# A change to a kernel

A Trainium2 kernel in raw Bass. Each change is traced through the code before it is run; then its result is given, and at the end why.

## The inputs

From the reference program:

~~~python
kernel_name = 'mk_adj_ffn_d1_adj_r2_300630'
_drawn_inputs = setup_inputs
def setup_inputs(seed: int=0):
    np.random.seed(seed)
    _w = jnp.asarray
    def _rec_inputs():
        import jax
        import jax.numpy as jnp
        _gk = jax.random.key(seed)
        x = -0.0002928 + 1 * jax.random.normal(jax.random.fold_in(_gk, 1), (64, 128, 128), jnp.float32)
        _a = jax.random.bernoulli(jax.random.fold_in(_gk, 2), 0.0625, (64, 128, 128))
        adj = _a.astype(jnp.int32)
        return (x, adj)
    x, adj = _rec_inputs()
    def _L0_gnn_setup():
        import jax, jax.numpy as jnp
        import numpy as np
        NEG_INF = -9000000000000000.0
        ALPHA = 0.2
        key = jax.random.key(seed)
        k1, k2, k3, k4 = jax.random.split(key, 4)
        B, N, Fin, Fout = (8, 1024, 128, 128)
        h = jax.random.normal(k1, (B, N, Fin), dtype=jnp.float32)
        adj = jax.random.randint(k2, (B, N, N), 0, 2, dtype=jnp.int32)
        W = jax.random.normal(k3, (Fin, Fout), dtype=jnp.float32) * 0.05
        a = jax.random.normal(k4, (2 * Fout, 1), dtype=jnp.float32) * 0.05
        return {'h': h, 'adj': adj, 'W': W, 'a': a}
    _L0_gnn_all = _L0_gnn_setup()
    _L0_gnn_in = {k: v for k, v in _L0_gnn_all.items() if k in ('W', 'a')}
    del _L0_gnn_all
    def _L0_ffn_setup():
        import jax, jax.numpy as jnp
        import numpy as np
        B, T, D, H, E = (16, 2048, 128, 256, 8)
        key = jax.random.key(seed)
        ks = jax.random.split(key, 5)
        x = jax.random.normal(ks[0], (B, T, D), dtype=jnp.float32)
        gate_w = jax.random.normal(ks[1], (D, E), dtype=jnp.float32) * 0.02
        gate_b = jnp.zeros((E,), dtype=jnp.float32)
        W1 = jax.random.normal(ks[2], (E, D, H), dtype=jnp.float32) * 0.02
        b1 = jnp.zeros((E, H), dtype=jnp.float32)
        W2 = jax.random.normal(ks[3], (E, H, D), dtype=jnp.float32) * 0.02
        b2 = jnp.zeros((E, D), dtype=jnp.float32)
        return {'x': x, 'gate_w': gate_w, 'gate_b': gate_b, 'W1': W1, 'b1': b1, 'W2': W2, 'b2': b2}
    _L0_ffn_all = _L0_ffn_setup()
    _L0_ffn_in = {k: v for k, v in _L0_ffn_all.items() if k in ('gate_w', 'gate_b', 'W1', 'b1', 'W2', 'b2')}
    del _L0_ffn_all
    return {'x': x, 'adj': adj, 'L0_gnn_W': _L0_gnn_in['W'], 'L0_gnn_a': _L0_gnn_in['a'], 'L0_ffn_gate_w': _L0_ffn_in['gate_w'], 'L0_ffn_gate_b': _L0_ffn_in['gate_b'], 'L0_ffn_W1': _L0_ffn_in['W1'], 'L0_ffn_b1': _L0_ffn_in['b1'], 'L0_ffn_W2': _L0_ffn_in['W2'], 'L0_ffn_b2': _L0_ffn_in['b2']}
def setup_inputs(seed=0):
    import zlib
    import numpy as np
    out = dict(_drawn_inputs(seed))
    spreads = {'L0_ffn_gate_b': (0.0, 0.49), 'L0_ffn_b1': (0.0, 0.8), 'L0_ffn_b2': (0.0, 0.365)}
    factors = {'L0_ffn_gate_w': 2.783, 'L0_ffn_W1': 6.515, 'L0_ffn_W2': 5.918}
    for name, (base, spread) in spreads.items():
        noise = np.random.default_rng([zlib.crc32(name.encode()), seed]).standard_normal(out[name].shape)
        drawn = base * np.exp(spread * noise) if base else spread * noise
        out[name] = jnp.asarray(drawn.astype(out[name].dtype))
    for name, factor in factors.items():
        out[name] = (out[name] * factor).astype(out[name].dtype)
    return out
~~~

## The kernel

This version passes the check below. Parts that the changes do not touch are left out, as marked.

~~~python
from contextlib import ExitStack
import concourse.bass as bass
from concourse import mybir
F32 = mybir.dt.float32
F32R = mybir.dt.float32r
BF16 = mybir.dt.bfloat16
I32 = mybir.dt.int32
ALU = mybir.AluOpType
ACT = mybir.ActivationFunctionType
AX_X = mybir.AxisListType.X
P = 128
GB = 8
E = 8
HC = 2
NC = E * (E - 1) // 2
REGION = 64 * P
NT = 64
NU = 2 * NT + NC - 1
LATE = NC
UP = 160
AHEAD = 6
WORDS = UP // 2
WE = P + 8 + 2 + 8
WK = P + 8 + 2
SHIFT, RSTD, CW, TOK = P, P + 1, P + 2, P + 2 + E
ROW = TOK + 1
ROW_STEP = 144
B1 = HC * P
W2C = B1 + HC
B2C = W2C + HC * P
WCOLS = B2C + P
XR = 24
WR = 8
HR = 4
XN = 4
ABSENT = -1000.0
TF = 128
FIELD = TF * E
WORD_MAX = ((E - 1) * TF + NT) * FIELD + NT * E + E - 1
HALF_MASK = -(2.0 ** 52)
SLOPE = 0.2
XB = 5
WB = 3
BOUNDED = "a word of the table holds two tiles (0 to 64) and two experts (0 to 7), a field each"
EPS = 1e-5
def build(nc, x, adj, W, a, gate_w, gate_b, W1, b1, W2, b2, out, sorted_rows):
    NG = x.shape[0] // GB
    N_GRAPHS = x.shape[0]
    x_v = x.rearrange("(i g) n d -> i n g d", g=GB)
    adj_v = adj.rearrange("(i g) n m -> i n g m", g=GB)
    out_v = out.rearrange("g n d -> (g n) d")
    with ExitStack() as ctx:
        def sb(name, shape, dt=F32):
            return ctx.enter_context(nc.sbuf_tensor(name, shape, dt))
        def sem(name):
            return ctx.enter_context(nc.semaphore(name))
        wh_ps = ctx.enter_context(nc.psum_tensor("wh_ps", [P, 3, 512], F32))
        at_ps = ctx.enter_context(nc.psum_tensor("at_ps", [P, 3, 512], F32))
        q_ps = ctx.enter_context(nc.psum_tensor("q_ps", [P, 1024], F32))
        ident = sb("ident", [P, P])
        mask_diag = sb("mask_diag", [P, P], BF16)
        mask_rows = sb("mask_rows", [32, P], BF16)
        ones_bf = sb("ones_bf", [P, 512], BF16)
        earlier = sb("earlier", [P, P], BF16)
        selector_raw = sb("selector_raw", [32, 2 * GB, P])
        selector = sb("selector", [32, 2 * GB, P], F32R)
        place_i = sb("place_i", [P, E], I32)
        place = sb("place", [P, E])
        class_i = sb("class_i", [P, NC], I32)
        class_no = sb("class_no", [P, NC])
        region_i = sb("region_i", [P, NC], I32)
        region = sb("region", [P, NC])
        first_i = sb("first_i", [P, NC], I32)
        pair = sb("pair", [P, 2, NC])
        expert_no = sb("expert_no", [P, E])
        member = sb("member", [P, 2, E, NC])
        lower = sb("lower", [P, E, E])
        slot_i = sb("slot_i", [P, NT], I32)
        slot_no = sb("slot_no", [P, NT])
        unit_i = sb("unit_i", [P, UP], I32)
        unit_no = sb("unit_no", [P, UP])
        value_cols = sb("value_cols", [P, 2, E + 1], BF16)
        part_i = sb("part_i", [P, 1], I32)
        part = sb("part", [P, 1])
        minus_half = sb("minus_half", [P, 2 * GB])
        half_col = sb("half_col", [P, 1])
        centre = sb("centre", [P, P])
        w_raw = sb("w_raw", [P, P])
        wT = sb("wT", [P, P])
        gate_raw = sb("gate_raw", [P, E])
        gate_a = sb("gate_a", [P, E + 2])
        w_ext = sb("w_ext", [P, WE])
        gb_row = sb("gb_row", [P, E])
        b1_rows = sb("b1_rows", [E * HC, P])
        b2_raw = sb("b2_raw", [65, E, P])
        b2_part = sb("b2_part", [65, E, P], BF16)
        b2_rest = sb("b2_rest", [65, E, P])
        experts = sb("experts", [P, E, WCOLS])
        unit_w = sb("unit_w", [P, WR, W2C])
        xnT = sb("xnT", [P, NT + 1, P])
        xin = xnT[:, 1:1 + XB * GB, :].rearrange("n (b g) d -> n b g d", g=GB)
        adj_sb = sb("adj_sb", [P, 2, GB * P], I32)
        mask = sb("mask", [P, 2, GB * P], BF16)
        bn = sb("bn", [P, 2 * GB, 6])
        stat = sb("stat", [P, 6, 2 * GB])
        minus_mean = sb("minus_mean", [P, GB, 2])
        rstd = sb("rstd", [P, 2, 2 * GB])
        bn_start = sb("bn_start", [P, 4, GB, 6])
        stat_start = sb("stat_start", [P, 5, GB])
        rstd_start = sb("rstd_start", [P, 4, GB])
        xT = sb("xT", [P, GB, P])
        wh = sb("wh", [P, WB, GB, WK + 1])
        x_gate = sb("x_gate", [P, N_GRAPHS, E])
        s_cols = sb("s_cols", [P, 2, 2, GB], F32R)
        s_rows = sb("s_rows", [32, P], F32R)
        scores = sb("scores", [P, GB * P])
        lrelu = sb("lrelu", [P, GB * P])
        less_max = sb("less_max", [P, GB])
        probs = sb("probs", [P, GB, P])
        probsT = sb("probsT", [P, GB, P])
        rowinv = sb("rowinv", [P, GB])
        rows = sb("rows", [P, N_GRAPHS + 1, ROW_STEP])
        logits = sb("logits", [P, N_GRAPHS, E])
        r_exp = sb("r_exp", [P, GB, E])
        key = sb("key", [P, GB, E])
        top = sb("top", [P, GB, E])
        key2 = sb("key2", [P, GB, E])
        top2 = sb("top2", [P, GB, E])
        weight = sb("weight", [P, GB, E])
        small = sb("small", [P, 16, GB])
        chosen = sb("chosen", [P, GB + 1, NC], BF16)
        rank = sb("rank", [P, 2, GB + 1, NC])
        slot = sb("slot", [P, GB, NC])
        pos_f = sb("pos_f", [P, GB])
        pos = sb("pos", [P, N_GRAPHS], I32)
        count = sb("count", [P, NC])
        cum = sb("cum", [P, 2, NC])
        before = sb("before", [P, NC])
        skip = sb("skip", [P, NC])
        passed = sb("passed", [P, 16, NC])
        row_f = sb("row_f", [P, 16])
        row_of = sb("row_of", [P, NT], I32)
        bounds = sb("bounds", [P, 2])
        until = sb("until", [P, NC])
        here = sb("here", [P, NC])
        here_e = sb("here_e", [P, E, NC])
        used = sb("used", [P, E])
        used_before = sb("used_before", [P, E, E])
        place_in = sb("place_in", [P, E])
        used_total = sb("used_total", [P, 1], BF16)
        unit_at = sb("unit_at", [P, E])
        units = sb("units", [P, E, UP], BF16)
        odd_units = sb("odd_units", [1, WORDS])
        table = sb("table", [1, WORDS], I32)
        xn = sb("xn", [P, XN, P])
        hid = sb("hid", [P, HR, HC, P])
        consts = sem("consts")
        x_loaded = [sem(f"x_loaded{k}") for k in range(XB)]
        adj_loaded = [sem(f"adj_loaded{k}") for k in range(2)]
        gnn_loaded = sem("gnn_loaded")
        gb_loaded = sem("gb_loaded")
        experts_loaded = sem("experts_loaded")
        b2_loaded = sem("b2_loaded")
        centre_ready = sem("centre_ready")
        filled = sem("filled")
        setup_pe = sem("setup_pe")
        setup_act = sem("setup_act")
        b2_step = sem("b2_step")
        start_step = sem("start_step")
        ln_step = sem("ln_step")
        rstd_start_ready = sem("rstd_start_ready")
        rstd_ready = sem("rstd_ready")
        mask_ready = sem("mask_ready")
        xT_done = sem("xT_done")
        xT_ready = sem("xT_ready")
        wh_done = sem("wh_done")
        wh_ready = sem("wh_ready")
        split_step = sem("split_step")
        s_done = sem("s_done")
        s_ready = sem("s_ready")
        scores_done = sem("scores_done")
        scores_copied = sem("scores_copied")
        lrelu_ready = sem("lrelu_ready")
        max_ready = sem("max_ready")
        exp_ready = sem("exp_ready")
        probsT_done = sem("probsT_done")
        probsT_ready = sem("probsT_ready")
        attn_done = sem("attn_done")
# ... lines 189 to 203 left out
        xn_ready = sem("xn_ready")
        xnT_done = sem("xnT_done")
        xnT_ready = sem("xnT_ready")
        weights_ready = sem("weights_ready")
        up_done = sem("up_done")
        hid_ready = sem("hid_ready")
        down_done = sem("down_done")
        o_added = sem("o_added")
        o_stored = sem("o_stored")
        LS = 4
        LN = 4
        RT = 20
        PL = 3
        def bank(ps, g):
            return ps[:, g // 3, :], g % 3
        def expert_in(word, k):
            return within(word >> 17 if k == 0 else word & (E - 1), E - 1)
        def tile_times(word, k, size):
            if k == 0:
                return within((word & ((TF - 1) * FIELD)) // 64 * (size * 64 // FIELD), NT * size)
            return within((word & ((TF - 1) * E)) * (size // E), NT * size)
        def of_unit(ps, n, width):
            return ps[:, n // 2 % 3, n % 2 * width:(n % 2 + 1) * width]
        def pair_end(n):
            return min(n // 2 * 2 + 2, NU)
        def within(value, most):
            return nc.s_assert_within(value, 0, most, skip_runtime_bounds_check_because=BOUNDED)
        block = ctx.enter_context(nc.Block())
        @block.sync
        def _(sp):
            def load_x(g):
                if g >= XB:
                    sp.wait_ge(x1_ready, g - XB + 1)
                sp.dma_start(xin[:, g % XB, :, :], x_v[g]).then_inc(x_loaded[g % XB], 16)
            def load_adj(g):
                if g >= 2:
                    sp.wait_ge(mask_ready, g - 1)
                sp.dma_start(adj_sb[:, g % 2, :].rearrange("n (g m) -> n g m", g=GB), adj_v[g])\
                    .then_inc(adj_loaded[g % 2], 16)
            load_x(0)
            sp.dma_start(w_raw[:, :], W).then_inc(gnn_loaded, 16)
            sp.dma_start(gate_raw[:, :], gate_w).then_inc(gnn_loaded, 16)
            sp.dma_start(gate_a[:, E:E + 1], a[0:P, :]).then_inc(gnn_loaded, 16)
            sp.dma_start(gate_a[:, E + 1:E + 2], a[P:2 * P, :]).then_inc(gnn_loaded, 16)
            sp.dma_start(b1_rows[:, :], b1.rearrange("e (c p) -> (e c) p", c=HC)).then_inc(gnn_loaded, 16)
            load_adj(0)
            load_x(1)
            load_adj(1)
            load_x(2)
            sp.dma_start(gb_row[:, :], gate_b.rearrange("(o e) -> o e", o=1).broadcast_to([P, E])).then_inc(gb_loaded, 16)
            sp.dma_start(experts[:, :, 0:B1], W1.rearrange("e d h -> d e h")).then_inc(experts_loaded, 16)
            w2_v = W2.rearrange("e (c p) d -> c p e d", c=HC)
            for c in range(HC):
                sp.dma_start(experts[:, :, W2C + c * P:W2C + (c + 1) * P], w2_v[c]).then_inc(experts_loaded, 16)
            b2_v = b2.rearrange("(o e) d -> o e d", o=1)
            sp.wait_ge(filled, 2)
            for k in range(3):
                sp.dma_start(b2_raw[32 * k:32 * k + 1, :, :], b2_v).then_inc(b2_loaded, 16)
            load_x(3)
            load_x(4)
            for g in range(2, NG):
                load_adj(g)
                if g + 3 < NG:
                    load_x(g + 3)
            sp.wait_ge(o_stored, 16 * NT)
        @block.gpsimd
        def _(pool):
            def rstd_of_start(g):
                pool.wait_ge(start_step, LS * g + LS)
                nc.gpsimd.tensor_tensor(rstd_start[:, g, :], stat_start[:, 4, :], minus_half[:, 0:GB], ALU.pow)\
                    .then_inc(rstd_start_ready, 1)
# ... lines 275 to 297 left out
            nc.gpsimd.iota(part_i[:, :], pattern=[[0, 1]], base=0, channel_multiplier=1)
            nc.gpsimd.iota(slot_i[:, :], pattern=[[P, NT]], base=0, channel_multiplier=1)
            nc.gpsimd.iota(unit_i[:, :], pattern=[[1, UP]], base=int(ABSENT), channel_multiplier=0)
            for hi in range(2, E + 1):
# ... lines 302 to 315 left out
            def sort_rows(first, last):
                for t in range(first, last):
                    nc.gpsimd.indirect_dma_start(
                        out=sorted_rows, out_offset=bass.IndirectOffsetOnAxis(ap=pos[:, t:t + 1], axis=0),
                        in_=rows[:, t + 1, 0:ROW], in_offset=None).then_inc(rows_sorted, 16)
            def rstd_of(i):
                w = GB if i + 4 >= NG else 2 * GB
                pool.wait_ge(ln_step, LN * i + LN)
                if i >= 2:
                    pool.wait_ge(wh_ready, min(i + 3, NG))
                nc.gpsimd.tensor_tensor(rstd[:, i % 2, 0:w], stat[:, 5, 0:w], minus_half[:, 0:w], ALU.pow)\
                    .then_inc(rstd_ready, 1)
# ... lines 328 to 347 left out
            def store_tile(q):
                pool.wait_ge(o_added, min(2 * q + LATE + 1, NU))
                nc.gpsimd.indirect_dma_start(
                    out=out_v, out_offset=bass.IndirectOffsetOnAxis(ap=rows[:, q + 1, TOK:TOK + 1].bitcast(I32), axis=0),
                    in_=rows[:, q + 1, 0:P], in_offset=None).then_inc(o_stored, 16)
            pool.wait_ge(rows_sorted, 16 * N_GRAPHS)
            first_store = 22
            stored = 0
            for q in range(NT):
                load_tile(q)
                if q >= first_store and (q - first_store) % 2 == 1:
                    store_tile(stored)
                    stored += 1
            for q in range(stored, NT):
                store_tile(q)
        @block.scalar
        def _(act):
            def make_mask(g):
                act.wait_ge(adj_loaded[g % 2], 16 * (g // 2) + 16)
                if g >= 2:
                    act.wait_ge(scores_done, 2 * (g - 1))
                nc.scalar.activation(mask[:, g % 2, :], adj_sb[:, g % 2, :], ACT.Sign, bias=half_col[:, :], scale=-1.0)\
                    .then_inc(mask_ready, 1)
            def copy_xT(g, h):
                act.wait_ge(xT_done, 2 * g + h + 1)
                if g >= 1:
                    act.wait_ge(wh_done, g)
                nc.scalar.activation(xT[:, 4 * h:4 * h + 4, :].rearrange("d g n -> d (g n)"), q_ps[:, h * 512:(h + 1) * 512],
                                     ACT.Copy).then_inc(xT_ready, 1)
# ... lines 377 to 396 left out
            def copy_s(g):
                act.wait_ge(s_done, g + 1)
                if g >= 1:
                    act.wait_ge(scores_done, 2 * g)
                nc.scalar.activation(s_rows[:, :], q_ps[0:32, 0:P], ACT.Copy).then_inc(s_ready, 1)
            def copy_scores(g, h):
                act.wait_ge(scores_done, 2 * g + h + 1)
                if g >= 1:
                    act.wait_ge(lrelu_ready, 2 * (g - 1) + h + 1)
                nc.scalar.activation(scores[:, h * 512:(h + 1) * 512], q_ps[:, h * 512:(h + 1) * 512], ACT.Copy)\
                    .then_inc(scores_copied, 1)
# ... lines 408 to 417 left out
            def copy_probsT(g, h):
                act.wait_ge(probsT_done, 2 * g + h + 1)
                if g >= 1 and h == 0:
                    act.wait_ge(attn_done, 3 * g)
                nc.scalar.activation(probsT[:, 4 * h:4 * h + 4, :].rearrange("m g n -> m (g n)"),
                                     q_ps[:, h * 512:(h + 1) * 512], ACT.Copy).then_inc(probsT_ready, 1)
            def exp_router(g):
                act.wait_ge(router_step, RT * g + 5)
                nc.scalar.activation(r_exp[:, :, :], logits[:, g * GB:(g + 1) * GB, :], ACT.Exp).then_inc(router_exp, 1)
            def copy_rank(g):
                act.wait_ge(rank_done, g + 1)
                if g >= 2:
                    act.wait_ge(place_step, PL * (g - 1))
                nc.scalar.activation(rank[:, g % 2, :, :].rearrange("n g c -> n (g c)"), q_ps[:, 0:(GB + 1) * NC], ACT.Copy)\
                    .then_inc(rank_ready, 1)
# ... lines 433 to 452 left out
            for i in range(NG):
                if 1 <= i and i + 1 < NG:
                    copy_s(i + 1)
                exp(i)
                if 1 <= i and i + 1 < NG:
                    copy_scores(i + 1, 0)
                    copy_scores(i + 1, 1)
# ... lines 460 to 482 left out
            def gelu(n):
                act.wait_ge(up_done, pair_end(n))
                if n >= HR:
                    act.wait_ge(down_done, n - HR + 1)
                for c in range(HC):
                    last = nc.scalar.activation(hid[:, n % HR, c, :], of_unit(wh_ps, n, HC * P)[:, c * P:(c + 1) * P], ACT.Gelu,
                                                bias=unit_w[:, n % WR, B1 + c:B1 + c + 1])
                last.then_inc(hid_ready, 1)
            def normalise(q):
                act.wait_ge(tile_loaded[q % XR], 16 * (q // XR) + 16)
                if q >= XN:
                    act.wait_ge(xnT_done, q - XN + 1)
                t = rows[:, q + 1, :]
                nc.scalar.activation(xn[:, q % XN, :], t[:, 0:P], ACT.Identity, bias=t[:, SHIFT:SHIFT + 1],
                                     scale=t[:, RSTD:RSTD + 1]).then_inc(xn_ready, 1)
            def copy_xnT(q):
                act.wait_ge(xnT_done, q + 1)
                nc.scalar.activation(xnT[:, q + 1, :], q_ps[:, (q % 2) * 512:(q % 2) * 512 + P], ACT.Copy)\
                    .then_inc(xnT_ready, 1)
            for q in range(5):
                normalise(q)
                if q >= 2:
                    copy_xnT(q - 2)
            for n in range(NU):
                gelu(n)
                if n % 2 == 1:
                    if n // 2 + 3 < NT:
                        copy_xnT(n // 2 + 3)
                    if n // 2 + 5 < NT:
                        normalise(n // 2 + 5)
        @block.vector
        def _(dve):
# ... lines 515 to 542 left out
            def leaky(g, h):
                cols = slice(h * 512, (h + 1) * 512)
                dve.wait_ge(scores_copied, 2 * g + h + 1)
                if g >= 1:
                    dve.wait_ge(exp_ready, 2 * (g - 1) + h + 1)
                nc.vector.scalar_tensor_tensor(out=lrelu[:, cols], in0=scores[:, cols], scalar=SLOPE, in1=scores[:, cols],
                                               op0=ALU.mult, op1=ALU.max).then_inc(lrelu_ready, 1)
            def row_max(g, h):
                dve.wait_ge(lrelu_ready, 2 * g + h + 1)
                nc.vector.tensor_reduce(less_max[:, 4 * h:4 * h + 4],
                                        lrelu[:, h * 512:(h + 1) * 512].rearrange("n (g m) -> n g m", g=4), AX_X, ALU.max,
                                        negate=True).then_inc(max_ready, 1)
            def softmax_shift(g):
                leaky(g, 0)
                leaky(g, 1)
                row_max(g, 0)
                row_max(g, 1)
            def row_sums(g, b):
                n = 3 if b < 2 else 2
                dve.wait_ge(attn_done, 3 * g + b + 1)
                nc.vector.reciprocal(rowinv[:, 3 * b:3 * b + n],
                                     at_ps[:, b, 0:n * (WK + 1)].rearrange("n (k c) -> n k c", k=n)[:, :, WK])\
                    .then_inc(rowinv_ready, 1)
# ... lines 566 to 583 left out
            def of_x1(i, k):
                if k == 0:
                    dve.wait_ge(x1_ready, i + 1)
                last = nc.vector.bn_stats(bn[:, k, :], rows[:, 1 + i * GB + k, 0:P])
                if k == GB - 1 and i + 4 >= NG:
                    last.then_inc(ln_step, 1)
            def of_x(i, k):
                g = i + 4
                if k == 0:
                    dve.wait_ge(x_loaded[g % XB], 16 * (g // XB) + 16)
                last = nc.vector.bn_stats(bn[:, GB + k, :], xin[:, g % XB, k, :])
                if k == GB - 1:
                    last.then_inc(ln_step, 1)
# ... lines 597 to 616 left out
            def over_e(t):
                return t[:, :, None].broadcast_to([P, GB, E])
            def of(t, g):
                return t[:, g * GB:(g + 1) * GB]
            def step(g, n):
                dve.wait_ge(router_step, RT * g + n)
# ... lines 623 to 629 left out
            def gate_scale(g):
                step(g, 1)
                nc.vector.tensor_tensor(of(logits, g), of(logits, g), over_e(rstd[:, g % 2, 0:GB]), ALU.mult)\
                    .then_inc(router_step, 1)
            def gate_bias(g):
                step(g, 2)
                nc.vector.tensor_tensor(of(logits, g), of(logits, g), gb_row[:, None, :].broadcast_to([P, GB, E]), ALU.add)\
                    .then_inc(router_step, 1)
            def gate_max(g):
                step(g, 3)
                nc.vector.tensor_reduce(m1, of(logits, g), AX_X, ALU.max).then_inc(router_step, 1)
            def gate_shift(g):
                step(g, 4)
                nc.vector.tensor_tensor(of(logits, g), of(logits, g), over_e(m1), ALU.subtract).then_inc(router_step, 1)
            def first_keys(g):
                step(g, 5)
                nc.vector.scalar_tensor_tensor(out=kk, in0=of(logits, g), scalar=0.0, in1=places, op0=ALU.is_ge, op1=ALU.mult)\
                    .then_inc(router_step, 1)
            def first_place(g):
                step(g, 6)
                nc.vector.tensor_reduce(k1, kk, AX_X, ALU.max).then_inc(router_step, 1)
            def first_is(g):
                step(g, 7)
                nc.vector.tensor_tensor(tt, places, over_e(k1), ALU.is_equal).then_inc(router_step, 1)
            def exp_total(g):
                dve.wait_ge(router_exp, g + 1)
                nc.vector.tensor_reduce(total, ex, AX_X, ALU.add).then_inc(router_step, 1)
            def others(g):
                step(g, 9)
                nc.vector.scalar_tensor_tensor(out=kk, in0=tt, scalar=-2.0, in1=ex, op0=ALU.mult, op1=ALU.add)
                nc.vector.reciprocal(p1, total).then_inc(router_step, 1)
            def second_max(g):
                step(g, 10)
                nc.vector.tensor_reduce(e2, kk, AX_X, ALU.max).then_inc(router_step, 1)
            def second_is(g):
                step(g, 11)
                nc.vector.tensor_tensor(kk2, kk, over_e(e2), ALU.is_ge).then_inc(router_step, 1)
            def second_keys(g):
                step(g, 12)
                nc.vector.tensor_tensor(kk2, kk2, places, ALU.mult)
                nc.vector.tensor_tensor(ww, ex, over_e(p1), ALU.mult).then_inc(router_step, 1)
            def second_place(g):
                step(g, 13)
                nc.vector.tensor_reduce(k2, kk2, AX_X, ALU.max).then_inc(router_step, 1)
            def pair_order(g):
                step(g, 14)
                nc.vector.tensor_tensor(hi, k1, k2, ALU.max)
                nc.vector.tensor_tensor(lo, k1, k2, ALU.min)
                nc.vector.tensor_tensor(tt2, places, over_e(k2), ALU.is_equal).then_inc(router_step, 1)
            def pair_sides(g):
                step(g, 15)
                nc.vector.scalar_tensor_tensor(out=tri, in0=hi, scalar=-3.0, in1=hi, op0=ALU.add, op1=ALU.mult)
                nc.vector.tensor_tensor(tt2, tt2, tt, ALU.add).then_inc(router_step, 1)
            def pair_class(g):
                step(g, 16)
                nc.vector.scalar_tensor_tensor(out=cls, in0=tri, scalar=0.5, in1=lo, op0=ALU.mult, op1=ALU.add)\
                    .then_inc(router_step, 1)
                nc.vector.tensor_tensor(rows[:, 1 + g * GB:1 + (g + 1) * GB, CW:CW + E], tt2, ww, ALU.mult)\
                    .then_inc(router_step, 1)
            def pair_chosen(g):
                step(g, 18)
                nc.vector.tensor_tensor(chosen[:, 0:GB, :], class_no[:, None, :].broadcast_to([P, GB, NC]),
                                        cls[:, :, None].broadcast_to([P, GB, NC]), ALU.is_equal).then_inc(router_step, 2)
            def slots(g):
                dve.wait_ge(rank_ready, g + 1)
                nc.vector.tensor_tensor(slot[:, :, :], rank[:, g % 2, 0:GB, :], chosen[:, 0:GB, :], ALU.mult)\
                    .then_inc(place_step, 1)
            def sum_slots(g):
                dve.wait_ge(place_step, PL * g + 1)
                nc.vector.tensor_reduce(pos_f[:, :], slot[:, :, :], AX_X, ALU.add).then_inc(place_step, 1)
            def store_slots(g):
                dve.wait_ge(place_step, PL * g + 2)
                nc.vector.tensor_copy(pos[:, g * GB:(g + 1) * GB], pos_f[:, :]).then_inc(place_step, 1)
# ... lines 703 to 776 left out
            for i in range(NG):
                if i == 0:
                    for b in range(3):
                        row_sums(0, b)
                        for k in range(3 * b, min(3 * b + 3, GB)):
                            x1(0, k)
                    gates(0)
# ... lines 784 to 787 left out
                    for k in range(GB):
                        of_x1(0, k)
                    for k in range(GB):
                        of_x(0, k)
                    norms(0)
                    split_s(2)
                else:
                    rows_and_first(i)
                    if i + 1 < NG:
                        softmax_shift(i + 1)
                    if i + 2 < NG:
                        split_s(i + 2)
                    norms_and_second(i)
                if i == 0:
                    nc.vector.memset(experts[:, :, B2C:WCOLS], 0.0).then_inc(b2_step, 1)
                    dve.wait_ge(b2_loaded, 48)
                    dve.wait_ge(b2_step, 1)
                    nc.vector.tensor_copy(b2_part[:, :, :], b2_raw[:, :, :]).then_inc(b2_step, 1)
                    dve.wait_ge(b2_step, 2)
                    nc.vector.tensor_copy(experts[0:1, :, B2C:WCOLS], b2_part[0:1, :, :])
                    nc.vector.tensor_tensor(b2_rest[:, :, :], b2_raw[:, :, :], b2_part[:, :, :], ALU.subtract)\
                        .then_inc(b2_step, 1)
                    dve.wait_ge(b2_step, 3)
                    nc.vector.tensor_copy(b2_part[:, :, :], b2_rest[:, :, :]).then_inc(b2_step, 1)
                    dve.wait_ge(b2_step, 4)
                    nc.vector.tensor_copy(experts[32:33, :, B2C:WCOLS], b2_part[32:33, :, :])
                    nc.vector.tensor_tensor(b2_raw[:, :, :], b2_rest[:, :, :], b2_part[:, :, :], ALU.subtract)\
                        .then_inc(b2_step, 1)
                    dve.wait_ge(b2_step, 5)
                    nc.vector.tensor_copy(experts[64:65, :, B2C:WCOLS], b2_raw[64:65, :, :]).then_inc(b2_step, 1)
            slots(NG - 2)
            sum_slots(NG - 2)
            store_slots(NG - 2)
            gate_sum(NG - 1)
            gate_scale(NG - 1)
            gate_bias(NG - 1)
            gate_max(NG - 1)
            gate_shift(NG - 1)
            first_keys(NG - 1)
            first_place(NG - 1)
            first_is(NG - 1)
            exp_total(NG - 1)
            others(NG - 1)
            second_max(NG - 1)
            second_is(NG - 1)
            second_keys(NG - 1)
            second_place(NG - 1)
            pair_order(NG - 1)
            pair_sides(NG - 1)
            pair_class(NG - 1)
            pair_chosen(NG - 1)
            slots(NG - 1)
            sum_slots(NG - 1)
            store_slots(NG - 1)
            base = rank[:, (NG - 1) % 2, GB, :]
            def table_wait(n):
                dve.wait_ge(table_step, n)
            nc.vector.tensor_tensor(cum[:, 0, :], base, region[:, :], ALU.subtract)
            nc.vector.tensor_copy(slot_no[:, :], slot_i[:, :])
            nc.vector.tensor_copy(unit_no[:, :], unit_i[:, :])
            nc.vector.tensor_scalar(expert_no[:, :], place[:, :], -1.0, float(E), ALU.mult, ALU.add)
            nc.vector.tensor_scalar(value_cols[:, 0, E:E + 1], part[:, :], 1.0, None, ALU.add)
            nc.vector.tensor_scalar(value_cols[:, 1, E:E + 1], part[:, :], float(E), float(E), ALU.mult, ALU.add)
            nc.vector.tensor_scalar(bounds[:, 0:1], part[:, :], float(P), None, ALU.mult)
            nc.vector.tensor_scalar(bounds[:, 1:2], part[:, :], float(P), float(P), ALU.mult, ALU.add).then_inc(table_step, 1)
            table_wait(1)
            nc.vector.tensor_scalar(value_cols[:, 0, 0:E], expert_no[:, :], float(TF), None, ALU.mult)
            nc.vector.tensor_copy(value_cols[:, 1, 0:E], expert_no[:, :])
            nc.vector.tensor_tensor(lower[:, :, :], expert_no[:, None, :].broadcast_to([P, E, E]),
                                    expert_no[:, :, None].broadcast_to([P, E, E]), ALU.is_lt)
            for k in range(2):
                nc.vector.tensor_tensor(member[:, k, :, :], pair[:, None, k, :].broadcast_to([P, E, NC]),
                                        expert_no[:, :, None].broadcast_to([P, E, NC]), ALU.is_equal)
            nc.vector.tensor_scalar(skip[:, :], cum[:, 0, :], -1.0, float(REGION), ALU.mult, ALU.add).then_inc(table_step, 1)
            k = 0
            for step in (1, 2, 4, 8, 16):
                table_wait(2 + k)
                nc.vector.tensor_copy(cum[:, (k + 1) % 2, 0:step], cum[:, k % 2, 0:step])
                nc.vector.tensor_tensor(cum[:, (k + 1) % 2, step:NC], cum[:, k % 2, step:NC], cum[:, k % 2, 0:NC - step],
                                        ALU.add).then_inc(table_step, 1)
                k += 1
            after = cum[:, k % 2, :]
            table_wait(7)
            def find_rows(c):
                if c >= 1:
                    dve.wait_ge(rows_known, c)
                at = slot_no[:, 16 * c:16 * c + 16]
                nc.vector.tensor_tensor(passed[:, :, :], at[:, :, None].broadcast_to([P, 16, NC]),
                                        after[:, None, :].broadcast_to([P, 16, NC]), ALU.is_ge).then_inc(table_step, 1)
                table_wait(3 * c + 8)
                nc.vector.tensor_tensor(passed[:, :, :], passed[:, :, :], skip[:, None, :].broadcast_to([P, 16, NC]),
                                        ALU.mult).then_inc(table_step, 1)
                table_wait(3 * c + 9)
                nc.vector.tensor_reduce(row_f[:, :], passed[:, :, :], AX_X, ALU.add).then_inc(table_step, 1)
                table_wait(3 * c + 10)
                nc.vector.tensor_tensor(row_of[:, 16 * c:16 * c + 16], at, row_f[:, :], ALU.add).then_inc(rows_known, 1)
            for c in range(4):
                find_rows(c)
            nc.vector.tensor_tensor(before[:, :], after, skip[:, :], ALU.add)
            nc.vector.tensor_scalar(until[:, :], after, bounds[:, 1:2], None, ALU.min)
            nc.vector.tensor_tensor(member[:, 0, :, :], member[:, 0, :, :], member[:, 1, :, :], ALU.add)\
                .then_inc(table_step, 1)
            table_wait(20)
            nc.vector.tensor_scalar(before[:, :], before[:, :], -float(REGION), bounds[:, 0:1], ALU.add, ALU.max)\
                .then_inc(table_step, 1)
            table_wait(21)
            nc.vector.tensor_tensor(here[:, :], before[:, :], until[:, :], ALU.is_lt).then_inc(table_step, 1)
            table_wait(22)
            nc.vector.tensor_tensor(here_e[:, :, :], member[:, 0, :, :], here[:, None, :].broadcast_to([P, E, NC]), ALU.mult)\
                .then_inc(table_step, 1)
            table_wait(23)
            nc.vector.tensor_reduce(used[:, :], here_e[:, :, :], AX_X, ALU.max).then_inc(table_step, 1)
            table_wait(24)
            with nc.allow_low_precision("a count of experts, 8 at most"):
                nc.vector.tensor_reduce(used_total[:, :], used[:, :], AX_X, ALU.add).then_inc(table_step, 1)
            nc.vector.tensor_tensor(used_before[:, :, :], lower[:, :, :], used[:, None, :].broadcast_to([P, E, E]), ALU.mult)\
                .then_inc(table_step, 1)
            table_wait(26)
            nc.vector.tensor_reduce(place_in[:, :], used_before[:, :, :], AX_X, ALU.add).then_inc(table_step, 1)
            table_wait(27)
            nc.vector.scalar_tensor_tensor(out=place_in[:, :], in0=used[:, :], scalar=ABSENT, in1=place_in[:, :],
                                           op0=ALU.mult, op1=ALU.add).then_inc(table_step, 1)
            table_wait(28)
            dve.wait_ge(starts_done, 1)
            nc.vector.tensor_tensor(unit_at[:, :], place_in[:, :], wh_ps[:, 2, 0:1].broadcast_to([P, E]), ALU.add)\
                .then_inc(table_step, 1)
            table_wait(29)
            nc.vector.tensor_tensor(units[:, :, :], unit_no[:, None, :].broadcast_to([P, E, UP]),
                                    unit_at[:, :, None].broadcast_to([P, E, UP]), ALU.is_equal).then_inc(table_step, 1)
            dve.wait_ge(table_done, 1)
            nc.vector.tensor_copy(odd_units[0:1, :], wh_ps[0:1, 1, 0:WORDS]).then_inc(table_step, 1)
            table_wait(31)
            nc.vector.scalar_tensor_tensor(out=table[0:1, :], in0=wh_ps[0:1, 0, 0:WORDS], scalar=float(FIELD),
                                           in1=odd_units[0:1, :], op0=ALU.mult, op1=ALU.add).then_inc(table_ready, 1)
            rows_flat = rows[:, :, :].rearrange("n t w -> n (t w)")
            def copy_weights(n, e):
                nc.vector.tensor_copy(unit_w[:, n % WR, :], experts[:, bass.ds(e, 1), 0:W2C]).then_inc(weights_ready, 1)
            def load_word(j):
                return nc.values_load(table[0:1, j:j + 1], engines=[mybir.EngineType.DVE], min_val=0, max_val=WORD_MAX,
                                      skip_runtime_bounds_check_because=BOUNDED)
            def combine(n, word):
                at = tile_times(word, n % 2, ROW_STEP)
                e = expert_in(word, n % 2)
                dve.wait_ge(down_done, pair_end(n))
                if n >= 1:
                    dve.wait_ge(o_added, n)
                o = rows_flat[:, bass.ds(at, P)]
                nc.vector.scalar_tensor_tensor(out=o, in0=of_unit(at_ps, n, P), scalar=rows_flat[:, bass.ds(at + e + CW, 1)],
                                               in1=o, op0=ALU.mult, op1=ALU.add).then_inc(o_added, 1)
            dve.wait_ge(table_ready, 1)
            dve.wait_ge(setup_act, 3)
            dve.wait_ge(experts_loaded, 48)
            words = [load_word(j) for j in range(AHEAD // 2 + 1)]
            for n in range(AHEAD):
                copy_weights(n, expert_in(words[n // 2], n % 2))
            for j in range((NU + 1) // 2):
                n = 2 * j
                for k in range(2):
                    if n + k + AHEAD < NU:
                        copy_weights(n + k + AHEAD, expert_in(words[j + AHEAD // 2], k))
                if n + 2 + AHEAD < NU:
                    words.append(load_word(j + 1 + AHEAD // 2))
                for k in range(2):
                    if n + k < NU:
                        combine(n + k, words[j])
        @block.tensor
        def _(pe):
            def keep_busy(count):
                for _ in range(count):
                    nc.tensor.matmul(q_ps[:, 0:512], ones_bf[:, 0:P], ones_bf[:, :], start=True, stop=True)
            pe.wait_ge(filled, 1)
            keep_busy(10)
            pe.wait_ge(centre_ready, 1)
            pe.wait_ge(gnn_loaded, 80)
            nc.tensor.matmul(wh_ps[:, 0, 0:P], centre[:, :], w_raw[:, :], start=True, stop=True)
            nc.tensor.matmul(wh_ps[:, 0, P:2 * P], w_raw[:, :], centre[:, :], start=True, stop=True).then_inc(setup_pe, 1)
            nc.tensor.matmul(wh_ps[:, 0, 2 * P:2 * P + E], centre[:, :], gate_raw[:, :], start=True, stop=True)\
                .then_inc(setup_pe, 1)
            nc.tensor.transpose(wh_ps[:, 1, 16:16 + E * HC], b1_rows[:, :], ident[0:E * HC, 0:E * HC])
            pe.wait_ge(setup_act, 1)
            nc.tensor.matmul(wh_ps[:, 1, 0:E + 2], wT[:, :], gate_a[:, :], start=True, stop=True).then_inc(setup_pe, 1)
            def turn_x(g):
                pe.wait_ge(x_loaded[g % XB], 16 * (g // XB) + 16)
                for h in range(2):
                    if g == 1:
                        pe.wait_ge(scores_copied, 1 + h)
                    elif g == 2:
                        pe.wait_ge(scores_copied, 3 + h)
                    elif g == 3:
                        pe.wait_ge(xT_ready, 5 + h)
                    elif g >= 4:
                        pe.wait_ge(probsT_ready, 2 * (g - 3) + 1 + h)
                        if g >= 5 and h == 0:
                            pe.wait_ge(rank_ready, g - 4)
                    for k in range(4 * h, 4 * h + 4):
                        last = nc.tensor.transpose(q_ps[:, k * P:(k + 1) * P], xin[:, g % XB, k, :], ident[:, :])
                    last.then_inc(xT_done, 1)
            def project(g):
                if g >= 1:
                    pe.wait_ge(wh_ready, g)
                else:
                    pe.wait_ge(setup_act, 3)
                for k in range(GB):
                    if k % 4 == 0:
                        pe.wait_ge(xT_ready, 2 * g + 1 + k // 4)
                    dst, o = bank(wh_ps, k)
                    last = nc.tensor.matmul(dst[:, o * WE:(o + 1) * WE], xT[:, k, :], w_ext[:, :], start=True, stop=True)
                last.then_inc(wh_done, 1)
            def score(g):
                pe.wait_ge(split_step, 2 * g + 2)
                if g == 0:
                    pe.wait_ge(consts, 6)
                if g == 0:
                    pe.wait_ge(xT_ready, 2)
                elif g == 1:
                    pe.wait_ge(probsT_ready, 2)
                elif g + 1 < NG:
                    pe.wait_ge(xT_ready, 2 * (g + 2))
                else:
                    pe.wait_ge(probsT_ready, 2 * (g - 1))
                    pe.wait_ge(rank_ready, g - 3)
                nc.tensor.transpose(q_ps[0:32, 0:P], s_cols[:, :, :, :].bitcast(F32).rearrange("n h w g -> n (h w g)"),
                                    ident[:, :]).then_inc(s_done, 1)
                pe.wait_ge(s_ready, g + 1)
                pe.wait_ge(mask_ready, g + 1)
                for h in range(2):
                    cols = slice(h * 512, (h + 1) * 512)
                    nc.tensor.matmul(q_ps[:, cols], mask_rows[:, :], ones_bf[0:32, :], start=True, stop=False)
                    nc.tensor.matmul(q_ps[:, cols], mask_diag[:, :], mask[:, g % 2, cols], start=False, stop=False)
                    nc.tensor.matmul(q_ps[:, cols], s_rows[:, :],
                                     selector[:, h * 4:(h + 1) * 4, :].rearrange("k g m -> k (g m)"), start=False, stop=False)
                    for k in range(h * 4, (h + 1) * 4):
                        last = nc.tensor.matmul(q_ps[:, k * P:(k + 1) * P], selector[:, GB + k, :], s_rows[:, :],
                                                start=False, stop=(k % 4 == 3))
                    last.then_inc(scores_done, 1)
            def attend(g):
                for h in range(2):
                    pe.wait_ge(exp_ready, 2 * g + 1 + h)
                    if g == 0:
                        pe.wait_ge(xT_ready, 3 + h)
                    else:
                        pe.wait_ge(scores_copied, 2 * min(g + 1, NG - 1) + 1 + h)
                    for k in range(4 * h, 4 * h + 4):
                        last = nc.tensor.transpose(q_ps[:, k * P:(k + 1) * P], probs[:, k, :], ident[:, :])
                    last.then_inc(probsT_done, 1)
                if g >= 1:
                    pe.wait_ge(logits_ready, g)
                for h in range(2):
                    pe.wait_ge(probsT_ready, 2 * g + 1 + h)
                    for k in range(4 * h, 4 * h + 4):
                        dst, o = bank(at_ps, k)
                        last = nc.tensor.matmul(dst[:, o * (WK + 1):(o + 1) * (WK + 1)], probsT[:, k, :], wh[:, g % WB, k, :],
                                                start=True, stop=True)
                        if k in (2, 5, 7):
                            last.then_inc(attn_done, 1)
            def count_ranks(g):
                pe.wait_ge(router_step, RT * (g + 1))
                if g >= 1:
                    pe.wait_ge(rank_ready, g)
                start_at = region if g == 0 else rank[:, (g - 1) % 2, GB, :]
                flat = chosen[:, :, :].rearrange("n g c -> n (g c)")
                nc.tensor.matmul(q_ps[:, 0:(GB + 1) * NC], earlier[:, :], flat[:, :], start=True, stop=False)
                for s in range(1, GB + 1):
                    nc.tensor.matmul(q_ps[:, s * NC:(GB + 1) * NC], ones_bf[:, 0:P], flat[:, 0:(GB + 1 - s) * NC],
                                     start=False, stop=False)
                nc.tensor.matmul(q_ps[:, 0:(GB + 1) * NC].rearrange("n (g c) -> n g c", c=NC), ident[:, :],
                                 start_at[:, None, :].broadcast_to([P, GB + 1, NC]), start=False, stop=True)\
                    .then_inc(rank_done, 1)
            turn_x(0)
            project(0)
            keep_busy(8)
            score(0)
            turn_x(1)
            project(1)
            keep_busy(8)
            for i in range(NG):
                if 1 <= i and i + 1 < NG:
                    score(i + 1)
                attend(i)
                if i == 0:
                    score(1)
                    turn_x(2)
                    project(2)
                if i >= 2:
                    count_ranks(i - 2)
                if i + 3 < NG:
                    turn_x(i + 3)
                    project(i + 3)
            count_ranks(NG - 2)
            count_ranks(NG - 1)
            pe.wait_ge(table_step, 25)
            nc.tensor.matmul(wh_ps[:, 2, 0:1], earlier[:, :], used_total[:, :], start=True, stop=True).then_inc(starts_done, 1)
            pe.wait_ge(table_step, 30)
            for odd in range(2):
                for e in range(E):
                    nc.tensor.matmul(wh_ps[0:1, odd, 0:WORDS], value_cols[:, odd, E:E + 1], units[:, e, odd:UP:2], start=(e == 0),
                                     stop=False)
                for e in range(1, E):
                    last = nc.tensor.matmul(wh_ps[0:1, odd, 0:WORDS], value_cols[:, odd, e:e + 1], units[:, e, odd:UP:2],
                                            start=False, stop=(e == E - 1))
            last.then_inc(table_done, 1)
            experts_bf = experts[:, :, :].bitcast(BF16)
            xnT_flat = xnT[:, :, :].rearrange("n t w -> n (t w)")
            def turn(q):
                pe.wait_ge(xn_ready, q + 1)
                if q >= 2:
                    pe.wait_ge(xnT_ready, q - 1)
                nc.tensor.transpose(q_ps[:, (q % 2) * 512:(q % 2) * 512 + P], xn[:, q % XN, :], ident[:, :]).then_inc(xnT_done, 1)
            def up(n, word):
                at = tile_times(word, n % 2, P)
                pe.wait_ge(weights_ready, n + 1)
                pe.wait_ge(xnT_ready, min(n // 2 + 1, NT))
                if n >= 6:
                    pe.wait_ge(hid_ready, pair_end(n - 6))
                for c in range(HC):
                    last = nc.tensor.matmul(of_unit(wh_ps, n, HC * P)[:, c * P:(c + 1) * P], unit_w[:, n % WR, c * P:(c + 1) * P],
                                            xnT_flat[:, bass.ds(at, P)], start=True, stop=True)
                last.then_inc(up_done, 1)
            def load_word(j):
                return nc.values_load(table[0:1, j:j + 1], engines=[mybir.EngineType.PE], min_val=0, max_val=WORD_MAX,
                                      skip_runtime_bounds_check_because=BOUNDED)
            def down(n, word):
                e = expert_in(word, n % 2)
                pe.wait_ge(hid_ready, n + 1)
                if n == 0:
                    pe.wait_ge(b2_step, 6)
                    pe.wait_ge(experts_loaded, 48)
                if n >= 6:
                    pe.wait_ge(o_added, pair_end(n - 6))
                b2_rows = experts_bf[0:65, bass.ds(e, 1), 2 * B2C + 1:2 * WCOLS:2]
                nc.tensor.matmul(of_unit(at_ps, n, P), ones_bf[0:65, 0:P], b2_rows, start=True, stop=False)
                for c in range(HC):
                    last = nc.tensor.matmul(of_unit(at_ps, n, P), hid[:, n % HR, c, :],
                                            experts[:, bass.ds(e, 1), W2C + c * P:W2C + (c + 1) * P],
                                            start=False, stop=(c == HC - 1))
                last.then_inc(down_done, 1)
            for q in range(3):
                turn(q)
            pe.wait_ge(table_ready, 1)
            words = [load_word(j) for j in range(2)]
            up(0, words[0])
            up(1, words[0])
            for j in range((NU + 1) // 2):
                n = 2 * j
                if j + 3 < NT:
                    turn(j + 3)
                for k in range(2, 4):
                    if n + k < NU:
                        up(n + k, words[j + 1])
                if n + 4 < NU:
                    words.append(load_word(j + 2))
                for k in range(2):
                    if n + k < NU:
                        down(n + k, words[j])
_INS = ["x", "adj", "L0_gnn_W", "L0_gnn_a", "L0_ffn_gate_w", "L0_ffn_gate_b", "L0_ffn_W1", "L0_ffn_b1", "L0_ffn_W2",
        "L0_ffn_b2"]
def kernel(**inputs):
    import numpy as np
    import concourse.bacc as bacc
    from concourse.bass_utils import run_bass_kernel_spmd
    nc = bacc.Bacc("TRN2", target_bir_lowering=False, num_devices=1)
    arrays, args = {}, []
    for name in _INS:
        v = np.ascontiguousarray(inputs[name])
        arrays[f"in_{name}"] = v
        args.append(nc.dram_tensor(f"in_{name}", v.shape, mybir.dt.from_np(v.dtype), kind="ExternalInput").ap())
    out = nc.dram_tensor("out_x", inputs["x"].shape, F32, kind="ExternalOutput").ap()
    sorted_rows = nc.dram_tensor("sorted_rows", (NC * REGION, ROW), F32, kind="Internal").ap()
    build(nc, *args, out, sorted_rows)
    r = run_bass_kernel_spmd(nc, [arrays], core_ids=[0])
    return r.results[0]["out_x"]
~~~

## The check

Each version is built for the chip and then run in the instruction-level simulator with its race detector on. The run must end, and the outputs must be finite and agree with the reference within bounds. A version can fail by a data race, a semaphore race, a deadlock, NaN or inf, wrong values, a read of memory that it has not written, or a refusal by the build. The simulator fills memory that was never written with NaN and refuses most reads of bytes that still belong to an earlier tile.

## Change 1, to the kernel above

~~~diff
--- before.py
+++ after.py
@@ -30,7 +30,7 @@
 B2C = W2C + HC * P
 WCOLS = B2C + P
 XR = 24
-WR = 8
+WR = 7
 HR = 4
 XN = 4
 ABSENT = -1000.0
@@ -940,16 +940,12 @@
             words = [load_word(j) for j in range(AHEAD // 2 + 1)]
             for n in range(AHEAD):
                 copy_weights(n, expert_in(words[n // 2], n % 2))
-            for j in range((NU + 1) // 2):
-                n = 2 * j
-                for k in range(2):
-                    if n + k + AHEAD < NU:
-                        copy_weights(n + k + AHEAD, expert_in(words[j + AHEAD // 2], k))
-                if n + 2 + AHEAD < NU:
-                    words.append(load_word(j + 1 + AHEAD // 2))
-                for k in range(2):
-                    if n + k < NU:
-                        combine(n + k, words[j])
+            for n in range(NU):
+                if n + AHEAD < NU:
+                    copy_weights(n + AHEAD, expert_in(words[(n + AHEAD) // 2], n % 2))
+                if n % 2 == 0 and n + 2 + AHEAD < NU:
+                    words.append(load_word((n + 2 + AHEAD) // 2))
+                combine(n, words[n // 2])
         @block.tensor
         def _(pe):
             def keep_busy(count):
@@ -1090,15 +1086,15 @@
             xnT_flat = xnT[:, :, :].rearrange("n t w -> n (t w)")
             def turn(q):
                 pe.wait_ge(xn_ready, q + 1)
-                if q >= 2:
+                if 2 <= q < 5:
                     pe.wait_ge(xnT_ready, q - 1)
                 nc.tensor.transpose(q_ps[:, (q % 2) * 512:(q % 2) * 512 + P], xn[:, q % XN, :], ident[:, :]).then_inc(xnT_done, 1)
             def up(n, word):
                 at = tile_times(word, n % 2, P)
-                pe.wait_ge(weights_ready, n + 1)
-                pe.wait_ge(xnT_ready, min(n // 2 + 1, NT))
-                if n >= 6:
-                    pe.wait_ge(hid_ready, pair_end(n - 6))
+                if n % 2 == 0:
+                    pe.wait_ge(weights_ready, pair_end(n))
+                    if n < 6 or n // 2 + 2 >= NT:
+                        pe.wait_ge(xnT_ready, min(n // 2 + 1, NT))
                 for c in range(HC):
                     last = nc.tensor.matmul(of_unit(wh_ps, n, HC * P)[:, c * P:(c + 1) * P], unit_w[:, n % WR, c * P:(c + 1) * P],
                                             xnT_flat[:, bass.ds(at, P)], start=True, stop=True)
@@ -1108,11 +1104,12 @@
                                       skip_runtime_bounds_check_because=BOUNDED)
             def down(n, word):
                 e = expert_in(word, n % 2)
-                pe.wait_ge(hid_ready, n + 1)
+                if n % 2 == 0:
+                    pe.wait_ge(hid_ready, pair_end(n))
                 if n == 0:
                     pe.wait_ge(b2_step, 6)
                     pe.wait_ge(experts_loaded, 48)
-                if n >= 6:
+                if n >= 6 and n % 2 == 0 and n + 2 >= NU:
                     pe.wait_ge(o_added, pair_end(n - 6))
                 b2_rows = experts_bf[0:65, bass.ds(e, 1), 2 * B2C + 1:2 * WCOLS:2]
                 nc.tensor.matmul(of_unit(at_ps, n, P), ones_bf[0:65, 0:P], b2_rows, start=True, stop=False)
~~~

### Trace

1. Hunks in order.
 - `WR = 8` becomes 7: `unit_w` is `[P, 7, 258]` and its slots are `n % 7`.
 - DVE main loop: one trip per unit, copy of unit n+6, perhaps a word load, then `combine(n)`. Touches `unit_w`, `weights_ready`, `words`, `o_added`.
 - `turn`: the wait on `xnT_ready` stays only for q = 2, 3, 4. Touches the two used banks of `q_ps`.
 - `up`: waits only at even n, `weights_ready` to `pair_end(n)`; the `xnT_ready` wait stays for n < 6 or n//2+2 >= 64; the `hid_ready` wait (`wh_ps` reuse) goes.
 - `down`: `hid_ready` to `pair_end(n)` at even n; the `o_added` wait (`at_ps` reuse) stays only for a last even n.

 Constants: NC = 28, NU = 155, units 0 to 154, pairs P = 0 to 77, the last one single. SBUF use shrinks.

2. Does the word list hold every index? It starts with words 0 to 3. Trip 0 uses `words[3]` and appends 4; trip 1 uses `words[3]`; trip 2 uses `words[4]` and appends 5. The last append is at n = 146 (154 < 155), word 77; trip 148 copies unit 154 from `words[77]`. Trips 149 to 154 copy nothing. The parity of n+6 is that of n, so `n % 2` picks the right field. All 155 units get a copy.

3. Is a slot of seven overwritten too early? Trip n writes slot (n+6)%7 = (n-1)%7, last holding unit n-1. Its readers are the matmuls of `up(n-1)` and the bias reads of `gelu(n-1)`. Just before it on DVE stands `combine(n-1)`, with `dve.wait_ge(down_done, pair_end(n))` evaluated at n-1. `down` of that pair follows `hid_ready >= pair_end`, incremented by the last GELU of the pair, which itself waited on `up_done`. Trip 7 as an example: copy 13 takes slot 6, unit 6; `combine(6)` waited for down_done 8, behind hid_ready 8. Trip 0 writes slot 6 for the first time. Trip 148: slot 0, unit 147, covered by down_done 148. Closed by the wait in `combine`.

4. Can the tensor engine write `wh_ps` over data GELU still reads, now that `hid_ready` is gone from `up`? Pair P uses bank P%3, last used by pair P-3. It is issued in PE trip j = P-1. Trip j-1 ended with `down` of pair P-2, whose even unit waited for hid_ready 2P-2; pair P-3 needs 2P-4. For P = 3 (n = 6): `down(2)` waited for 4, and 2 is enough. For P = 77: `down(150)` waited for 152, and 150 is needed. The waits precede the later matmuls in PE program order, so this holds.

5. The `q_ps` bank for `turn(q)` was last read by `copy_xnT(q-2)`. For q >= 5 only `xn_ready >= q+1` remains. On ACT, n = 1 issues `copy_xnT(3)` then `normalise(5)`; n = 2q-9 issues `copy_xnT(q-2)` then `normalise(q)`. Does the completion of `normalise(q)` cover the copy? The Trainium skill's PSUM page gives ScalarE and VectorE queues as strict FIFO, with engine-attached increments firing on completion. These are real ACTIVATEs, not sequencer nops, so the earlier one is finished. The VectorE page's warning about same-engine reads after writes concerns a later instruction starting early on the same engine, not another engine waiting on the later completion. For q = 4, `normalise(4)` precedes `copy_xnT(2)`, and exactly q = 2, 3, 4 keep their wait. Last, q = 63: ACT n = 117 gives `copy_xnT(61)`, then `normalise(63)`.

6. `up` of pair P needs tiles 0 to P in `xnT`, that is `copy_xnT(P)`. In the same PE trip, `turn(P+2)` comes first, with xn_ready P+3, from `normalise(P+2)`, issued after `copy_xnT(P)` when P+2 >= 5. So P >= 3, n >= 6: P = 3 uses `turn(5)` after `copy_xnT(3)`. `turn(P+2)` exists only while P+2 < 64; from P = 62 the condition `n // 2 + 2 >= NT` keeps the explicit wait. P = 61 uses `turn(63)`, which covers copy 61. Odd units need the same tile count. No gap at either end.

7. `at_ps` reuse: `down` of pair P overwrites bank P%3, read by combines 2P-6 and 2P-5. Before it in PE trip P stands `up(2P+2)`, waiting for weights_ready 2P+4. That increment is copy 2P+3, in DVE trip 2P-3, after `combine(2P-4)`; and `combine(2P-4)` already waited for o_added 2P-4, so both readers had finished. At P = 3: weights_ready 10, copy 9 in trip 3, after `combine(2)`; 0 and 1 are done. At P = 76: `up(154)` waits for min(156, 155) = 155, copy 154 in trip 148, after `combine(147)`; units 146 and 147 are needed. Here 147 directly precedes the copy and is covered by VectorE FIFO and completion of the copy. P = 77 has no following `up`, and `n + 2 >= NU` is true for 154, so o_added 150 is waited for explicitly. At 152, 154 >= 155 is false, which is the P = 76 case.

8. Does `down(2P)` waiting for both GELUs make a cycle? `gelu(2P+1)` needs up_done of pair P (previous PE trip) and down_done 2P-2, pair P-2 and earlier. The ACT work before it includes `copy_xnT(P+2)`, needing `turn(P+2)` in PE trip P-1. All precede `down(2P)`. `hid` slots still follow `down_done >= n-3`. At 154 the target is 155, reached.

9. Does the later weight copy cause a cycle? `up` of pair P, in PE trip P-1, needs copy 2P+1, behind `combine(2P-6)`, which needs down_done 2P-4 from trip P-3. For P = 3: copy 7 after `combine(0)`, needing down_done 2 from trip 0. `turn(P+2)` needs `normalise(P+2)`, behind `gelu(2P-5)`, pair P-3. Nothing waits on later PE work.

10. Odd units without their own waits: the even one asked for `pair_end`, so `up(n+1)` has its weights and `down(n+1)` its `hid`. `weights_ready`, `hid_ready`, `xn_ready` each have one incrementing engine here, with rising thresholds, so no wait can be met by a foreign increment.

11. Left out: `load_tile` and others; nothing printed ties them to `unit_w` or the dropped waits. `store_tile` keeps its `o_added` wait.

12. No fault was found. The riskiest access is `down(152)` writing `at_ps` bank 1 after `combine(147)` read it; `pe.wait_ge(weights_ready, pair_end(n))` in `up(154)`, with copy 154 queued behind `combine(147)`, closes it. The boundary conditions match the trips where each implied order starts and ends. The version is expected to pass.

Verdict before the run: it passes the check (chance of passing: 94 in 100).

### Result

The version passed the check. It also gave the right result on a Trainium2 chip.

## Why change 1 passed

A near version failed with a data race:

~~~text
PsumBankConflict: PSUM bank conflict (core 0): Activation READ(q_ps) and the earlier PE WRITE(q_ps) both use PSUM bank 6, partitions 0-31, and nothing orders them: the earlier instruction is PE instruction #521 and engine Activation is only synchronized with PE instructions through #519.
Prior Instruction I-8681 :  PE Matmult wait:S[xn_ready]>=3 out=[dt.float32@q_ps_set:[[1024, 128], [1, 128]]] in=[dt.float32@ident_set:[[128, 128], [1, 128]], dt.float32@xn_set+256:[[512, 128], [1, 128]]] start_tensor_calc=True stop_tensor_calc=True is_transpose=True tile_size=(128, 128) tile_position=(0, 0)  update:S[xnT_done]++1
[cut]
~~~

From that version to this one:

~~~diff
--- before.py
+++ after.py
@@ -1087,4 +1087,6 @@
             def turn(q):
                 pe.wait_ge(xn_ready, q + 1)
+                if 2 <= q < 5:
+                    pe.wait_ge(xnT_ready, q - 1)
                 nc.tensor.transpose(q_ps[:, (q % 2) * 512:(q % 2) * 512 + P], xn[:, q % XN, :], ident[:, :]).then_inc(xnT_done, 1)
             def up(n, word):
~~~

The easiest place to break is the start of `turn`, where a transpose reuses a `q_ps` bank two tiles later. From q = 5 on, `pe.wait_ge(xn_ready, q + 1)` is enough: in the unit loop ACT issues `copy_xnT(q - 2)` before `normalise(q)`. The ScalarE queue is strict FIFO and engine-attached increments fire on completion, as the Trainium skill's PSUM page says.

In the preamble `for q in range(5)` the order is reversed: `normalise(q)` comes before `copy_xnT(q-2)`. So for q = 2, 3 and 4 `xn_ready` says nothing about the copy, and `if 2 <= q < 5: pe.wait_ge(xnT_ready, q - 1)` supplies the order.

The near version lacks exactly that wait. Its message shows a transpose waiting for `S[xn_ready]>=3` and reading `xn_set+256`, slot 2: this is `turn(2)`, PE #521. It writes bank 6. The ACT read is ordered only through #519, which fits `turn(0)` and the wait `xnT_done >= 1` of `copy_xnT(0)`; that reader is likely, since the message does not name its instruction. The rule on bank × quadrant is the PSUM page's; the missing order follows from code and message.

The dropped `wh_ps` and `at_ps` waits are implied by `down` of pair P-2 and by the `weights_ready` wait of the preceding `up`.

The trace in hindsight. The forecast was right. Step 5 decided it: it placed the change of ACT order between q = 4 and q = 5 and matched it to "exactly q = 2, 3, 4 keep their wait", the very wait whose absence raced in the near version. Steps 3, 4, 6 and 7 recount correctly: slot (n-1)%7; hid_ready 2P-2 against 2P-4; `turn(P+2)` up to P = 61; copy 154 in trip 148 behind `combine(147)`. 

The result settles for the checker the FIFO cover of `combine(147)` in step 7 and the absence of a cycle in steps 8 and 9. The chip gave the right result too. Step 11 rested in part on left-out lines, `load_tile` among them. Step 12 named `down(152)` as riskiest; the near version's run shows `turn` failing instead, a point step 5 had already closed.

To carry over. When a direct wait on a buffer's reader is dropped because another increment of the same engine implies it, check the issue order of the read and that increment separately in the preamble, the steady loop and the tail. Keep the direct wait for every trip where the increment is issued before the read and nothing else orders the two.
